# A change to a kernel

A Trainium2 kernel in Tile for eight cores. Each change is traced through the code before it is run; then its result is given, and at the end why.

## The reference

~~~python
import numpy as np
import jax
import jax.numpy as jnp
def _softmax(x, axis=-1):
    return jax.nn.softmax(x, axis=axis)
def _gelu(x):
    return jax.nn.gelu(x, approximate=True)
def _silu(x):
    return jax.nn.silu(x)
def _sigmoid(x):
    return jax.nn.sigmoid(x)
def _layernorm(x, axis=-1, eps=1e-5):
    m = jnp.mean(x, axis=axis, keepdims=True)
    v = jnp.var(x, axis=axis, keepdims=True)
    return (x - m) / jnp.sqrt(v + eps)
def _scatter_add(tgt, idx, src, axis=0):
    return tgt.at[idx].add(src)
def _segment_sum(src, seg, n):
    return jax.ops.segment_sum(src, seg, n)
kernel_name = 'mk_conv_seq_d1_conv_nhwc256_79adce'
def setup_float32(seed: int = 0):
    np.random.seed(seed)
    _w = jnp.asarray
    def _rec_inputs():
        import jax
        import jax.numpy as jnp
        _gk = jax.random.key(0)
        x = -0.0002928 + 1 * jax.random.normal(jax.random.fold_in(_gk, 1), (4, 64, 64, 256), jnp.float32)
        return x
    x = _rec_inputs()
    def _L0_conv_setup():
        import jax, jax.numpy as jnp
        import numpy as np
        key = jax.random.key(0)
        ks = jax.random.split(key, 8)
        B, W, H, C = (4, 64, 64, 256)
        C2 = C // 2
        s = 0.05
        x = jax.random.normal(ks[0], (B, W, H, C), dtype=jnp.float32)
        Wq = jax.random.normal(ks[1], (C, C2), dtype=jnp.float32) * s
        bq = jax.random.normal(ks[2], (C2,), dtype=jnp.float32) * s
        Wk = jax.random.normal(ks[3], (C, C2), dtype=jnp.float32) * s
        bk = jax.random.normal(ks[4], (C2,), dtype=jnp.float32) * s
        Wv = jax.random.normal(ks[5], (C, C), dtype=jnp.float32) * s
        bv = jax.random.normal(ks[6], (C,), dtype=jnp.float32) * s
        gamma = jnp.array([0.5], dtype=jnp.float32)
        return {'x': x, 'Wq': Wq, 'bq': bq, 'Wk': Wk, 'bk': bk, 'Wv': Wv, 'bv': bv, 'gamma': gamma}
    _L0_conv_all = _L0_conv_setup()
    _L0_conv_in = {k: v for k, v in _L0_conv_all.items() if k in ('Wq', 'bq', 'Wk', 'bk', 'Wv', 'bv', 'gamma', )}
    del _L0_conv_all
    return {
        "x": x,
        "L0_conv_Wq": _L0_conv_in["Wq"],
        "L0_conv_bq": _L0_conv_in["bq"],
        "L0_conv_Wk": _L0_conv_in["Wk"],
        "L0_conv_bk": _L0_conv_in["bk"],
        "L0_conv_Wv": _L0_conv_in["Wv"],
        "L0_conv_bv": _L0_conv_in["bv"],
        "L0_conv_gamma": _L0_conv_in["gamma"],
    }
def reference_float32(x, L0_conv_Wq, L0_conv_bq, L0_conv_Wk, L0_conv_bk, L0_conv_Wv, L0_conv_bv, L0_conv_gamma):
    import jax
    import jax.numpy as jnp
    def _L0_conv_ref(x, Wq, bq, Wk, bk, Wv, bv, gamma):
        import jax, jax.numpy as jnp
        import numpy as np
        B, W, H, C = x.shape
        N = W * H
        q = jnp.einsum('bwhc,cd->bwhd', x, Wq) + bq
        k = jnp.einsum('bwhc,cd->bwhd', x, Wk) + bk
        v = jnp.einsum('bwhc,cd->bwhd', x, Wv) + bv
        pq = q.reshape(B, -1, N)
        pk = k.reshape(B, -1, N)
        pv = v.reshape(B, -1, N)
        energy = jnp.einsum('bcn,bcm->bnm', pq, pk)
        attention = jax.nn.softmax(energy, axis=-1)
        out = jnp.einsum('bcm,bnm->bcn', pv, attention)
        out = out.reshape(B, W, H, C)
        return gamma * out + x
    def _gn(v, G=32, eps=1e-5):
        B_, H_, W_, C_ = v.shape
        g = v.reshape(B_, H_, W_, G, C_ // G)
        m = jnp.mean(g, axis=(1, 2, 4), keepdims=True)
        s = jnp.var(g, axis=(1, 2, 4), keepdims=True)
        return ((g - m) / jnp.sqrt(s + eps)).reshape(v.shape)
    def _ln_c(v, eps=1e-6):
        m = jnp.mean(v, axis=-1, keepdims=True)
        s = jnp.var(v, axis=-1, keepdims=True)
        return (v - m) / jnp.sqrt(s + eps)
    def _ln_t(v, eps=1e-5):
        m = jnp.mean(v, axis=-1, keepdims=True)
        s = jnp.var(v, axis=-1, keepdims=True)
        return (v - m) / jnp.sqrt(s + eps)
    def _to_tokens(v):
        B_, H_, W_, C_ = v.shape
        return v.reshape(B_, H_ * W_, C_)
    def _from_tokens(t, like):
        return t.reshape(like.shape)
    x = _L0_conv_ref(x, L0_conv_Wq, L0_conv_bq, L0_conv_Wk, L0_conv_bk, L0_conv_Wv, L0_conv_bv, L0_conv_gamma)
    return x
def setup_inputs():
    return {k: jnp.asarray(v).astype(jnp.bfloat16) for k, v in setup_float32(0).items()}
def reference(**inputs):
    out = reference_float32(**{k: v.astype(jnp.float32) for k, v in inputs.items()})
    return jax.tree.map(lambda v: v.astype(jnp.bfloat16), out)
~~~

## The kernel

This version passes the check below.

~~~python
from concourse import bass, masks, mybir
from concourse import replica_groups as RG
from concourse.libnrt import PhysicalAddress
F32 = mybir.dt.float32
I32 = mybir.dt.int32
BF16 = mybir.dt.bfloat16
ACTF = mybir.ActivationFunctionType
ALU = mybir.AluOpType
AX = mybir.AxisListType
ET = mybir.EngineType
CHUNKS = [(0, 512), (512, 512), (1024, 512), (1536, 256), (1792, 256)]
NP = 19
SUMLAG = 4
S_MIN = 2.0**-80
S_MAX = 2.0**100
def input_shard_spec():
    return {"x": (("core_a", "core_b"), None, None, None)}
def _peer(arm, r):
    base = arm.logical - arm.logical % 8
    me = RG.logical_to_physical_core_id(arm.logical, arm.node_id_4)
    to = RG.logical_to_physical_core_id(base + r, arm.node_id_4)
    pa = PhysicalAddress.from_phys(to)
    mask = RG.get_dma_mask_from_physical(me, to)
    return dict(pid=pa.pnc, routing_id=arm.pa.rid, dma_engine_mask=mask)
def _n_engines(arm, src, dst):
    base = arm.logical - arm.logical % 8
    a = RG.logical_to_physical_core_id(base + src, arm.node_id_4)
    b = RG.logical_to_physical_core_id(base + dst, arm.node_id_4)
    return bin(RG.get_dma_mask_from_physical(a, b)).count("1")
def kernel(tc, ins, outs):
    nc = tc.nc
    x, out = ins["x"], outs[0]
    xf = x[:, :, :, :].flatten()
    nch = len(CHUNKS)
    h_v = nc.vector.partition_id() % 2
    h_a = nc.scalar.partition_id() % 2
    with (
        tc.sbuf_pool(name="const", bufs=1) as cp,
        tc.sbuf_pool(name="work", bufs=1) as wp,
        tc.psum_pool(name="ps", bufs=2) as pp,
    ):
        ones = cp.tile([128, 512], BF16, name="ones")
        nc.vector.memset(ones[:], 1.0)
        one1 = cp.tile([1, 1], F32, name="one1")
        nc.vector.memset(one1[:], 1.0)
        ident = cp.tile([128, 128], BF16, name="ident")
        masks.make_identity(nc, ident[:])
        xl = cp.tile([128, 2, 8, 256], BF16, name="xl")
        xsrc = xf.rearrange("(c g k j e) -> c g k j e", c=128, g=2, k=2, j=8)
        xr = cp.tile([128, 2, 2, 1024], BF16, name="xr")
        xrsrc = xf.rearrange("(c g a k e) -> c g a k e", c=128, g=2, a=2, k=2)
        wqk = cp.tile([128, 2, 256], BF16, name="wqk")
        wv = cp.tile([128, 2, 256], BF16, name="wv")
        bqk = cp.tile([128, 256], BF16, name="bqk")
        bvt = cp.tile([128, 2], BF16, name="bvt")
        gam = cp.tile([128, 1], BF16, name="gam")
        bvf = cp.tile([128, 2], F32, name="bvf")
        gamf = cp.tile([128, 1], F32, name="gamf")
        tiny = cp.tile([128, 1], F32, name="tiny")
        nc.gpsimd.memset(tiny[:], 1e-35)
        sh = cp.tile([128, 1], F32, name="sh")
        for arm in tc.SwitchCoreId([ET.SP], n=128):
            k = arm.logical % 2
            for g in range(2):
                for q in range(2):
                    nc.sync.dma_start(
                        out=xl[:, g, 4 * q : 4 * q + 4, :], in_=xsrc[:, g, k, 4 * q : 4 * q + 4, :]
                    )
            nc.sync.dma_start(out=wv[:], in_=ins["L0_conv_Wv"][:, :].rearrange("(k p) d -> p k d", p=128))
        nc.scalar.dma_start(out=wqk[:, :, 0:128], in_=ins["L0_conv_Wq"][:, :].rearrange("(k p) d -> p k d", p=128))
        nc.scalar.dma_start(out=wqk[:, :, 128:256], in_=ins["L0_conv_Wk"][:, :].rearrange("(k p) d -> p k d", p=128))
        nc.scalar.dma_start(out=bqk[:, 128:256], in_=ins["L0_conv_bk"][:].partition_broadcast(128))
        nc.gpsimd.dma_start(out=bqk[:, 0:128], in_=ins["L0_conv_bq"][:].partition_broadcast(128))
        nc.gpsimd.dma_start(
            out=bvt[:], in_=ins["L0_conv_bv"][:].rearrange("(k p) -> p k", p=128), allow_slow_non_contiguous=True
        )
        nc.gpsimd.dma_start(out=gam[:], in_=ins["L0_conv_gamma"][:].partition_broadcast(128))
        tl = cp.tile([1, 1], F32, name="tl")
        nc.scalar.activation(out=tl[:], in_=one1[:], func=ACTF.Exp)
        xT = cp.tile([128, 2, 2, 8, 128], BF16, name="xT")
        Q = cp.tile([128, 16, 128], BF16, name="Q")
        Ks = cp.tile([128, 128], BF16, name="Ks")
        Kall = cp.tile([128, 2, 2, 8, 128], BF16, name="Kall")
        Vq = [cp.tile([128, 2, 4, 2, 256], BF16, name=f"V{q}") for q in range(2)]
        wl = CHUNKS[-1][1]
        units = [(ci, 0, 2, 0, CHUNKS[ci][1]) for ci in range(nch - 2)]
        units += [(nch - 2, g, 1, 0, CHUNKS[-2][1]) for g in range(2)]
        units += [(nch - 1, g, 1, 0, wl) for g in range(2)]
        recv = [cp.tile([128, 8, gn, cw], BF16, name=f"recv{i}") for i, (_, _, gn, _, cw) in enumerate(units)]
        Kt = Kall[:, :, :, :, :].rearrange("c g h j d -> c (g h j) d")
        lim = cp.tile([128, 16], F32, name="lim")
        flag = cp.tile([128, 16], BF16, name="flag")
        fall = cp.tile([128, 8, 16], BF16, name="fall")
        fint = cp.tile([128, 1], I32, name="fint")
        def vt(rho):
            h, j, e = rho // 16, rho % 16 // 2, rho % 2
            return Vq[j // 4][:, h, j % 4, e, :]
        Qf = Q[:].rearrange("c j d -> c (j d)")
        ov = ovs = out[:, :, :, :].rearrange("b w h c -> b (w h c)").rearrange(
            "b (c g a k n) -> c b k g a n", c=128, g=2, a=2, k=2
        )
        with tc.collective(
            replica_groups=[list(range(8))],
            shared_outs=[Kall[:], Vq[0][:], Vq[1][:], fall[:]] + [t[:] for t in recv],
            sems=5 + len(units),
        ) as cc, tc.manual_schedule(engines={ET.PE, ET.DVE, ET.Activation}):
            def ps_e(shape, dt=F32):
                return pp.tile(shape, dt, name="e", tag="e", bufs=2)
            def ps_a(shape, dt=F32):
                return pp.tile(shape, dt, name="a", tag="a", bufs=2)
            warm = ps_e([128, 512])
            for i in range(8):
                nc.tensor.matmul(warm[:], lhsT=ones[:, 0:128], rhs=ones[:], start=True, stop=True)
            def tr(q, g):
                dst = xT[:, :, g, 4 * q : 4 * q + 4, :]
                parts = [(ps_e, 0, 2), (ps_a, 2, 2)] if q == 0 and g == 0 else [(ps_a, 0, 4)]
                for alloc, j0, nj in parts:
                    ps = alloc([128, nj, 2, 128], BF16)
                    for j in range(nj):
                        for k in range(2):
                            nc.tensor.transpose(
                                out=ps[:, j, k, :],
                                in_=xl[:, g, 4 * q + j0 + j, k * 128 : (k + 1) * 128],
                                identity=ident[:],
                            )
                    s, d = ps[:].rearrange("p j k c -> p k j c"), dst[:, :, j0 : j0 + nj, :]
                    if alloc is ps_e:
                        nc.vector.tensor_copy(out=d, in_=s)
                    else:
                        nc.scalar.copy(out=d, in_=s)
            bb = bqk[:].rearrange("c (a d) -> c a d", a=2)
            def proj(ps, g, js, c0, c1):
                for i, j in enumerate(js):
                    for k in range(2):
                        nc.tensor.matmul(
                            ps[:, i, :],
                            lhsT=xT[:, k, g, j, :],
                            rhs=wqk[:, k, c0:c1],
                            start=k == 0,
                            stop=k == 1,
                        )
            def kput(ps, g, j0, nj):
                nc.vector.tensor_tensor(
                    out=Kall[:, g, bass.ds(h_v, 1), j0 : j0 + nj, :].rearrange("c o j d -> c (o j) d"),
                    in0=ps,
                    in1=bb[:, 1:2, :].to_broadcast([128, nj, 128]),
                    op=ALU.add,
                )
            def qput(ps, g, q):
                i0 = g * 8 + 4 * q
                nc.vector.tensor_tensor(
                    out=Q[:, i0 : i0 + 4, :], in0=ps, in1=bb[:, 0:1, :].to_broadcast([128, 4, 128]), op=ALU.add
                )
            def qproj(g, q):
                ps = ps_a([128, 4, 128])
                proj(ps, g, range(4 * q, 4 * q + 4), 0, 128)
                qput(ps[:], g, q)
            def vproj(jp, e, dve=False):
                ps = ps_a([128, 2, 256])
                for jj in range(2):
                    for k in range(2):
                        nc.tensor.matmul(
                            ps[:, jj, :],
                            lhsT=wv[:, k, e * 128 : (e + 1) * 128],
                            rhs=xT[:, k, :, 2 * jp + jj, :],
                            start=k == 0,
                            stop=k == 1,
                        )
                jl = 2 * jp % 4
                dst = Vq[jp // 2][:, bass.ds(h_v if dve else h_a, 1), jl : jl + 2, e, :].rearrange(
                    "p o j c -> p (o j) c"
                )
                if dve:
                    nc.vector.tensor_scalar(
                        out=dst, in0=ps[:], scalar1=bvf[:, e : e + 1], scalar2=None, op0=ALU.add
                    )
                else:
                    nc.scalar.activation(out=dst, in_=ps[:], func=ACTF.Identity, bias=bvt[:, e : e + 1])
            def send_k(g):
                for arm in tc.SwitchCoreId([ET.Pool], n=128):
                    r = arm.logical % 8
                    cc.remote_dma(Kall[:, g, r % 2], Kall[:, g, r % 2], remote_sem=cc.sems[g], **_peer(arm, r ^ 1))
                    cc.wait_inc(cc.sems[g], _n_engines(arm, r ^ 1, r), acquire=[Kall[:, g, 1 - r % 2]])
            def send_v(q):
                for arm in tc.SwitchCoreId([ET.Pool], n=128):
                    r = arm.logical % 8
                    v = Vq[q]
                    cc.remote_dma(v[:, r % 2], v[:, r % 2], remote_sem=cc.sems[2 + q], **_peer(arm, r ^ 1))
                    if q:
                        for a in range(2):
                            nc.gpsimd.dma_start(out=xr[:, :, a, :], in_=xrsrc[:, :, a, r % 2, :])
                    cc.wait_inc(cc.sems[2 + q], _n_engines(arm, r ^ 1, r), acquire=[v[:, 1 - r % 2]])
            mx = wp.tile([128, 1], BF16, name="mx")
            m1 = wp.tile([1, 1], BF16, name="m1")
            nshift = cp.tile([128, 1], F32, name="nshift")
            tr(0, 0)
            ps = ps_e([128, 4, 256])
            proj(ps[:, 0:2, :], 0, range(2), 0, 256)
            tr(1, 0)
            proj(ps[:, 2:4, :], 0, range(2, 4), 0, 256)
            kput(ps[:, :, 128:256], 0, 0, 4)
            qput(ps[:, :, 0:128], 0, 0)
            nc.vector.tensor_tensor(out=Ks[:], in0=ps[:, 0, 128:256], in1=bb[:, 1, :], op=ALU.add)
            tr(0, 1)
            tr(1, 1)
            ps = ps_e([128, 4, 128])
            proj(ps, 0, range(4, 8), 128, 256)
            kput(ps[:], 0, 4, 4)
            send_k(0)
            pse = ps_a([128, 512])
            nc.tensor.matmul(pse[:], lhsT=Ks[:], rhs=Qf[:, 0:512], start=True, stop=True)
            nc.vector.reduce_max(out=mx[:], in_=pse[:], axis=AX.X)
            ps = ps_e([128, 8, 128])
            proj(ps[:, 0:4, :], 1, range(4), 128, 256)
            vproj(0, 0)
            proj(ps[:, 4:8, :], 1, range(4, 8), 128, 256)
            psm = ps_a([1, 128], BF16)
            nc.tensor.transpose(out=psm[:], in_=mx[:], identity=ident[:])
            kput(ps[:, 0:4, :], 1, 0, 4)
            nc.vector.reduce_max(out=m1[:], in_=psm[:], axis=AX.X)
            kput(ps[:, 4:8, :], 1, 4, 4)
            send_k(1)
            vproj(0, 1)
            psb = ps_a([128, 1])
            nc.tensor.matmul(psb[:], lhsT=ones[0:1, 0:128], rhs=m1[:], start=True, stop=True)
            nc.vector.tensor_scalar(out=sh[:], in0=psb[:], scalar1=-2.0, scalar2=80.0, op0=ALU.mult, op1=ALU.add)
            nc.vector.tensor_scalar(out=nshift[:], in0=psb[:], scalar1=-1.0, scalar2=16.0, op0=ALU.mult, op1=ALU.add)
            nc.vector.tensor_tensor(out=nshift[:], in0=nshift[:], in1=sh[:], op=ALU.min)
            nc.vector.tensor_copy(out=bvf[:], in_=bvt[:])
            nc.vector.tensor_copy(out=gamf[:], in_=gam[:])
            fill = [
                lambda: vproj(1, 0),
                lambda: (vproj(1, 1, True), send_v(0)),
                lambda: vproj(2, 0, True),
                lambda: vproj(2, 1, True),
                lambda: vproj(3, 0, True),
                lambda: (vproj(3, 1, True), send_v(1)),
                lambda: qproj(0, 1),
                lambda: qproj(1, 0),
                lambda: qproj(1, 1),
            ]
            steps = []
            for ci, (n0, w) in enumerate(CHUNKS):
                T = 1024 // w
                for t in range(0, 32, T):
                    steps.append((ci, n0, w, T, t))
            P, acc, acs, pair, rinv = {}, {}, {}, {}, {}
            sfin = {}
            todo = []
            def emit_e(i):
                ci, n0, w, T, t = steps[i]
                ps = ps_e([128, T, w])
                for u in range(T):
                    nc.tensor.matmul(ps[:, u, :], lhsT=Kt[:, t + u, :], rhs=Qf[:, n0 : n0 + w], start=True, stop=True)
                p = wp.tile([128, T, w], BF16, name="p", tag="p", bufs=NP)
                nc.scalar.activation(out=p[:], in_=ps[:], func=ACTF.Exp, bias=nshift[:, 0:1], scale=1.0)
                P[i] = p
                if t // T % 2:
                    todo.append((i + (4 if i < 12 else 0), i))
            def fold(cur, m, w, dt):
                while m > 1:
                    m //= 2
                    nxt = wp.tile([128, m, w], dt, name="part", tag=f"part{m}{dt}", bufs=1)
                    nc.vector.tensor_tensor(out=nxt[:], in0=cur[:, 0:m, :], in1=cur[:, m : 2 * m, :], op=ALU.add)
                    cur = nxt
                return cur
            def emit_adds(i):
                ci, n0, w, T, t = steps[i]
                j = t // T
                p = P[i]
                pr = wp.tile([128, T, w], BF16, name="pr", tag="pr", bufs=2)
                nc.vector.tensor_tensor(out=pr[:], in0=P[i - 1][:], in1=p[:], op=ALU.add)
                if j == 1:
                    pair[ci] = pr
                    return
                if j == 3:
                    acs[ci] = wp.tile([128, T, w], F32, name="acs", tag="acs", bufs=2)
                src = pair[ci] if j == 3 else acs[ci]
                if ci == nch - 1 and t + T >= 32 - 2 * T:
                    if t + T < 32:
                        nc.vector.tensor_tensor(out=acs[ci][:], in0=src[:], in1=pr[:], op=ALU.add)
                        early = fold(acs[ci], T, w, F32)
                        acs[ci] = early
                    else:
                        late = fold(pr, T, w, BF16)
                        sb = wp.tile([128, 1, w], BF16, name="fold", tag="fold1", bufs=2)
                        nc.vector.tensor_tensor(out=sb[:], in0=src[:], in1=late[:], op=ALU.add)
                        sfin[i + 4] = (ci, sb, w)
                    return
                nc.vector.tensor_tensor(out=acs[ci][:], in0=src[:], in1=pr[:], op=ALU.add)
                if t + T == 32:
                    cur, m = acs[ci], T
                    while m > 1:
                        m //= 2
                        nxt = wp.tile([128, m, w], BF16 if m == 1 else F32, name="fold", tag=f"fold{m}", bufs=2)
                        nc.vector.tensor_tensor(out=nxt[:], in0=cur[:, 0:m, :], in1=cur[:, m : 2 * m, :], op=ALU.add)
                        cur = nxt
                    sfin[i + 4] = (ci, cur, w)
            def emit_sum(ci, sb, w):
                ps = ps_e([128, 2, 512])
                nc.tensor.matmul(ps[:, 0, 0:w], lhsT=ones[:, 0:128], rhs=sb[:, 0, :], start=True, stop=True)
                nb, b0 = w // 128, CHUNKS[ci][0] // 128
                for b in range(nb):
                    nc.tensor.matmul(
                        ps[:, 1, b : b + 1], lhsT=sb[:, 0, b * 128 : (b + 1) * 128], rhs=ones[:, 0:1],
                        start=True, stop=True,
                    )
                s = wp.tile([128, w], F32, name="s", tag="s", bufs=2)
                nc.scalar.activation(out=s[:], in_=ps[:, 0, 0:w], func=ACTF.Identity, bias=tiny[:, 0:1])
                nc.scalar.copy(out=lim[:, b0 : b0 + nb], in_=ps[:, 1, 0:nb])
                r = wp.tile([128, w], F32, name="rinv", tag="rinv", bufs=2)
                nc.vector.reciprocal(out=r[:], in_=s[:])
                rinv[ci] = r
                if ci == nch - 1:
                    send_flag()
            def send_flag():
                ok = wp.tile([128, 2, 16], F32, name="ok")
                nc.vector.tensor_scalar(out=ok[:, 0, :], in0=lim[:], scalar1=S_MIN, scalar2=None, op0=ALU.is_ge)
                nc.vector.tensor_scalar(out=ok[:, 1, :], in0=lim[:], scalar1=S_MAX, scalar2=None, op0=ALU.is_le)
                okm = wp.tile([128, 1], F32, name="okm")
                nc.vector.tensor_reduce(out=okm[:], in_=ok[:], axis=AX.XY, op=ALU.min)
                nc.vector.tensor_scalar(
                    out=flag[:], in0=okm[:].to_broadcast([128, 16]), scalar1=0.5, scalar2=None, op0=ALU.is_lt
                )
                sem = cc.sems[4 + len(units)]
                cc.remote_dma_broadcast_einops(fall[:], flag[:], remote_sem=sem, repeat="R p f -> S p R f")
                cc.wait_inc(sem, 16, acquire=[fall[:]])
            def finish_unit(ui):
                ci, g0, gn, c0, w = units[ui]
                n0 = CHUNKS[ci][0] + c0
                rc = recv[ui]
                o = wp.tile([128, gn, w], F32, name="o", tag="o", bufs=2)
                nc.vector.scalar_tensor_tensor(
                    out=o[:], in0=acc[ci, g0, c0][:, g0 : g0 + gn, c0 : c0 + w], scalar=gam[:, 0:1],
                    in1=rinv[ci][:, c0 : c0 + w].unsqueeze(1).to_broadcast([128, gn, w]),
                    op0=ALU.mult, op1=ALU.mult,
                )
                a0, nn = n0 // 1024, n0 % 1024
                nc.vector.tensor_tensor(
                    out=rc[:, 0], in0=o[:], in1=xr[:, g0 : g0 + gn, a0, nn : nn + w], op=ALU.add
                )
                final = ui >= len(units) - 2
                for arm in tc.SwitchCoreId([ET.Pool, ET.SP] + ([ET.Activation] if final else []), n=128):
                    r = arm.logical % 8
                    if r != 0:
                        cc.remote_dma(rc[:, r], rc[:, 0], remote_sem=cc.sems[4 + ui], **_peer(arm, 0))
                    else:
                        cc.wait_inc(
                            cc.sems[4 + ui],
                            sum(_n_engines(arm, s, 0) for s in range(1, 8)),
                            acquire=[rc[:, 1:8]],
                        )
                        for g in range(gn):
                            for k in range(2):
                                eng = nc.scalar if final and k else nc.sync
                                eng.dma_start(
                                    out=ov[:, :, k, g0 + g, a0, nn : nn + w],
                                    in_=rc[:, :, g, :].rearrange("c (b k) n -> c b k n", k=2)[:, :, k, :],
                                )
            av = []
            for ui, (ci, g0, gn, c0, cw) in enumerate(units):
                av += [(i, ui) for i, s in enumerate(steps) if s[0] == ci]
            def emit_av(a):
                i, ui = av[a]
                ci, g0, gn, c0, cw = units[ui]
                T, t = steps[i][3], steps[i][4]
                if t == 0:
                    acc[ci, g0, c0] = ps_a([128, 2, 512])
                for u in range(T):
                    for g in range(g0, g0 + gn):
                        nc.tensor.matmul(
                            acc[ci, g0, c0][:, g, c0 : c0 + cw],
                            lhsT=vt(t + u)[:, g * 128 : (g + 1) * 128],
                            rhs=P[i][:, u, c0 : c0 + cw],
                            start=(t + u == 0),
                            stop=(t + u == 31),
                        )
                if t + T == 32:
                    finish_unit(ui)
            n = len(steps)
            a = done = 0
            def advance(to):
                nonlocal a, done
                while a < len(av) and done < to:
                    done += units[av[a][1]][2] * units[av[a][1]][4] / (2 * CHUNKS[units[av[a][1]][0]][1])
                    emit_av(a)
                    a += 1
            for i in range(n):
                emit_e(i)
                if i in sfin:
                    emit_sum(*sfin.pop(i))
                if i < len(fill):
                    fill[i]()
                while todo and todo[0][0] <= i:
                    emit_adds(todo.pop(0)[1])
                lag = 5 if i < 12 else 6 if i < 22 else 7 if i < 32 else 8 if i < 42 else 9
                advance(i + 1 - lag)
            advance(n - 9 + SUMLAG)
            emit_sum(*sfin.popitem()[1])
            advance(n)
            fm = wp.tile([128, 1], BF16, name="fm")
            nc.vector.tensor_reduce(out=fm[:], in_=fall[:], axis=AX.XY, op=ALU.max)
            psf = ps_e([1, 1])
            nc.tensor.matmul(psf[:], lhsT=fm[:], rhs=ones[:, 0:1], start=True, stop=True)
            nc.vector.tensor_scalar(out=fint[0:1, :], in0=psf[:], scalar1=0.5, scalar2=None, op0=ALU.is_gt)
        redo = nc.values_load(
            fint[0:1, 0:1], min_val=0, max_val=1, skip_runtime_bounds_check_because="a comparison's 0 or 1"
        )
        with tc.If(redo > 0):
            every = nc.dram_tensor("every", [8, 128, 2, 2048], BF16)
            so = xl[:].rearrange("c g j (u d) -> c g (j u) d", d=128)
            Kf = Kall[:].rearrange("c g h j d -> c (g h j d)")
            xv = xr[:].rearrange("c g a (i d) -> c g (a i) d", d=128)
            with tc.For_i(0, 16, 1) as i:
                qd = wp.tile([128, 128], BF16, name="qd")
                nc.vector.tensor_copy(out=qd[:], in_=Q[:, bass.ds(i, 1), :].rearrange("c o d -> c (o d)"))
                mxs = wp.tile([128, 4], F32, name="mxs")
                sums = wp.tile([128, 4], F32, name="sums")
                nmax = wp.tile([128, 1], F32, name="nmax")
                tot = wp.tile([128, 1], F32, name="tot")
                pn = [wp.tile([128, 1024], BF16, name="p", tag="p", bufs=NP) for _ in range(4)]
                def energies(k):
                    ps = pp.tile([128, 2, 512], F32, name="e", tag="e", bufs=2)
                    for u in range(2):
                        m0 = k * 1024 + u * 512
                        nc.tensor.matmul(ps[:, u, :], lhsT=qd[:], rhs=Kf[:, m0 : m0 + 512], start=True, stop=True)
                    return ps
                for k in range(4):
                    nc.vector.tensor_reduce(out=mxs[:, k : k + 1], in_=energies(k)[:], axis=AX.XY, op=ALU.max)
                nc.vector.tensor_reduce(out=tot[:], in_=mxs[:], axis=AX.X, op=ALU.max)
                nc.vector.tensor_scalar(out=nmax[:], in0=tot[:], scalar1=-1.0, scalar2=None, op0=ALU.mult)
                for k in range(4):
                    nc.scalar.activation(
                        out=pn[k][:], in_=energies(k)[:].rearrange("p u m -> p (u m)"), func=ACTF.Exp,
                        bias=nmax[:, 0:1], scale=1.0, accum_out=sums[:, k : k + 1],
                    )
                rs = wp.tile([128, 1], F32, name="rs")
                nc.vector.tensor_reduce(out=tot[:], in_=sums[:], axis=AX.X, op=ALU.add)
                nc.vector.reciprocal(out=rs[:], in_=tot[:])
                for k in range(4):
                    nc.vector.tensor_scalar(
                        out=pn[k][:], in0=pn[k][:], scalar1=rs[:, 0:1], scalar2=None, op0=ALU.mult
                    )
                av = pp.tile([128, 2, 512], F32, name="a", tag="a", bufs=2)
                for k in range(4):
                    tp = pp.tile([128, 8, 128], BF16, name="e", tag="e", bufs=2)
                    for u in range(8):
                        nc.tensor.transpose(out=tp[:, u, :], in_=pn[k][:, u * 128 : (u + 1) * 128], identity=ident[:])
                    pt = wp.tile([128, 8, 128], BF16, name="p", tag="p", bufs=NP)
                    nc.scalar.copy(out=pt[:], in_=tp[:])
                    for u in range(8):
                        rho = 8 * k + u
                        for g in range(2):
                            nc.tensor.matmul(
                                av[:, g, 0:128],
                                lhsT=vt(rho)[:, g * 128 : (g + 1) * 128],
                                rhs=pt[:, u, :],
                                start=rho == 0,
                                stop=rho == 31,
                            )
                ag = wp.tile([128, 2, 128], F32, name="ag")
                nc.vector.tensor_scalar(
                    out=ag[:], in0=av[:, :, 0:128], scalar1=gamf[:, 0:1], scalar2=None, op0=ALU.mult
                )
                nc.vector.tensor_tensor(
                    out=so[:, :, bass.ds(i, 1), :].rearrange("c g o d -> c g (o d)"),
                    in0=ag[:],
                    in1=xv[:, :, bass.ds(i, 1), :].rearrange("c g o d -> c g (o d)"),
                    op=ALU.add,
                )
            sf = so.rearrange("c g i d -> c g (i d)")
            with tc.collective(replica_groups=[list(range(8))], shared_outs=[every[:]], sems=1) as c2:
                c2.remote_dma_broadcast_einops(
                    every[:], sf, remote_sem=c2.sems[0], repeat="R c g n -> S R c g n"
                )
                c2.wait_inc(c2.sems[0], 16, acquire=[every[:]])
            ea = every[:].rearrange("r c g (a n) -> r c g a n", a=2)
            for r in range(8):
                for g in range(2):
                    nc.gpsimd.dma_start(
                        out=ovs[:, r // 2, r % 2, g, :, :], in_=ea[r, :, g, :, :]
                    )
~~~

## The check

Each version is built for the chip and then run in the instruction-level simulator with its race detector on. The run must end, and the outputs must be finite and agree with the reference within bounds. A version can fail by a data race, a semaphore race, a deadlock, NaN or inf, wrong values, a read of memory that it has not written, or a refusal by the build. The simulator fills memory that was never written with NaN and refuses most reads of bytes that still belong to an earlier tile. Tile gives a tile its slot at its first write; tiles of one tag take their slots in the order in which the code first writes them, while other ready work may be reordered; a deadlock over slots is found when the kernel is built.

## Change 1, to the kernel above

~~~diff
--- before.py
+++ after.py
@@ -32,8 +32,6 @@
     x, out = ins["x"], outs[0]
     xf = x[:, :, :, :].flatten()
     nch = len(CHUNKS)
-    h_v = nc.vector.partition_id() % 2
-    h_a = nc.scalar.partition_id() % 2
     with (
         tc.sbuf_pool(name="const", bufs=1) as cp,
         tc.sbuf_pool(name="work", bufs=1) as wp,
@@ -141,7 +139,7 @@
                         )
             def kput(ps, g, j0, nj):
                 nc.vector.tensor_tensor(
-                    out=Kall[:, g, bass.ds(h_v, 1), j0 : j0 + nj, :].rearrange("c o j d -> c (o j) d"),
+                    out=Kall[:, g, 0, j0 : j0 + nj, :],
                     in0=ps,
                     in1=bb[:, 1:2, :].to_broadcast([128, nj, 128]),
                     op=ALU.add,
@@ -167,9 +165,7 @@
                             stop=k == 1,
                         )
                 jl = 2 * jp % 4
-                dst = Vq[jp // 2][:, bass.ds(h_v if dve else h_a, 1), jl : jl + 2, e, :].rearrange(
-                    "p o j c -> p (o j) c"
-                )
+                dst = Vq[jp // 2][:, 0, jl : jl + 2, e, :]
                 if dve:
                     nc.vector.tensor_scalar(
                         out=dst, in0=ps[:], scalar1=bvf[:, e : e + 1], scalar2=None, op0=ALU.add
@@ -179,17 +175,17 @@
             def send_k(g):
                 for arm in tc.SwitchCoreId([ET.Pool], n=128):
                     r = arm.logical % 8
-                    cc.remote_dma(Kall[:, g, r % 2], Kall[:, g, r % 2], remote_sem=cc.sems[g], **_peer(arm, r ^ 1))
-                    cc.wait_inc(cc.sems[g], _n_engines(arm, r ^ 1, r), acquire=[Kall[:, g, 1 - r % 2]])
+                    cc.remote_dma(Kall[:, g, 1], Kall[:, g, 0], remote_sem=cc.sems[g], **_peer(arm, r ^ 1))
+                    cc.wait_inc(cc.sems[g], _n_engines(arm, r ^ 1, r), acquire=[Kall[:, g, 1]])
             def send_v(q):
                 for arm in tc.SwitchCoreId([ET.Pool], n=128):
                     r = arm.logical % 8
                     v = Vq[q]
-                    cc.remote_dma(v[:, r % 2], v[:, r % 2], remote_sem=cc.sems[2 + q], **_peer(arm, r ^ 1))
+                    cc.remote_dma(v[:, 1], v[:, 0], remote_sem=cc.sems[2 + q], **_peer(arm, r ^ 1))
                     if q:
                         for a in range(2):
                             nc.gpsimd.dma_start(out=xr[:, :, a, :], in_=xrsrc[:, :, a, r % 2, :])
-                    cc.wait_inc(cc.sems[2 + q], _n_engines(arm, r ^ 1, r), acquire=[v[:, 1 - r % 2]])
+                    cc.wait_inc(cc.sems[2 + q], _n_engines(arm, r ^ 1, r), acquire=[v[:, 1]])
             mx = wp.tile([128, 1], BF16, name="mx")
             m1 = wp.tile([1, 1], BF16, name="m1")
             nshift = cp.tile([128, 1], F32, name="nshift")
~~~

### Trace

1. The diff, hunk by hunk.
 - Hunk 1 removes `h_v` and `h_a`, the registers holding partition id modulo 2.
 - Hunk 2: `kput` writes `Kall[:, g, 0, j0 : j0 + nj, :]` instead of the slot of the core's own parity.
 - Hunk 3: `vproj` writes `Vq[jp // 2][:, 0, jl : jl + 2, e, :]` instead of the parity slot.
 - Hunk 4: `send_k` sends slot 0 to the peer's slot 1 and acquires slot 1. `send_v` does the same on `sems[2 + q]`. Semaphores, counts, tags, PSUM tiles and buffer sizes stay as they were.

2. Names. Do any uses of `h_v` or `h_a` remain? The printed uses were in `kput` and `vproj`, and both are rewritten. The slow path's `bass.ds` calls use `i`. No name is left dangling.

3. Shapes. `Kall` is [128, 2, 2, 8, 128], so `[:, g, 0, j0:j0+4, :]` is [128, 4, 128]. That equals `ps[:, :, 128:256]` and the broadcast bias. `Vq` is [128, 2, 4, 2, 256]. For jp = 3, `jl` = 6 % 4 = 2 and dst is [128, 2, 256] with a step of 512 elements over j, equal to `ps`. The outputs are SBUF bf16 with PSUM inputs on VectorE or ScalarE. `kput` has one PSUM tensor and one SBUF tensor, within the PSUM page's limit of one PSUM tensor input for VectorE. The operands are legal.

4. Are slots 0 and 1 both filled before they are read? For g = 0, `kput(ps[:, :, 128:256], 0, 0, 4)` and `kput(ps[:], 0, 4, 4)` fill j 0..7 of slot 0 before `send_k(0)`. For g = 1 the two `kput` calls of 4 come before `send_k(1)`. For V, q = 0 needs jp 0 and 1, each with e 0 and 1: `vproj(0,0)`, `vproj(0,1)`, `vproj(1,0)` and `vproj(1,1,True)` precede `send_v(0)`. jp 2 and 3 precede `send_v(1)`. Slot 1 arrives from the peer under `acquire=[Kall[:, g, 1]]` and `acquire=[v[:, 1]]`. Every byte read has a writer.

5. Can the peer's write race with a local access? The peer writes only slot 1, and local engines write only slot 0. Local reads of slot 1 (`Kt[:, t + u, :]`, `vt`) follow the acquire. The outgoing transfer reads slot 0, which nothing rewrites. The removed parity slices carried no wait that the fixed slots need. No new race appears.

6. Semaphores. `cc.sems[g]` still receives one remote transfer, with count `_n_engines(arm, r ^ 1, r)`. The sender r ^ 1 uses the mask for its pair with r, as before. Each core sends and then waits, so there is no cycle: both sends precede both waits.

7. What tokens does a slot hold? The load is `xf.rearrange("(c g k j e) -> c g k j e", c=128, g=2, k=2, j=8)` with k = the core's parity. So token = 32c + 16g + 8k + j. After the change, slot 0 is the core's own k, and slot 1 is 1 - k. On an even core slot s holds k = s, as before. On an odd core slot s holds k = 1 - s. A softmax over keys does not mind their order, provided K and V are permuted alike. Are they?

8. K side. The projected keys have 128 channels, reshaped to (128, 4096). The flat index is token*128 + d, so row c = token // 32 and m = (16g + 8k + j)*128 + d. The key block of 128 is therefore 16g + 8k + j. The code reads `"c g h j d -> c (g h j) d"`, index 16g + 8h + j. On an odd core h = 1 - k, so index t holds true key block t with bit 3 flipped, t xor 8.

9. V side. The values have 256 channels, reshaped to (256, 4096). The flat index is token*256 + ch, with 16 tokens to a row: the row is 2c + g and m = (8k + j)*256 + ch. The block of 128 is 16k + 2j + e with e = ch // 128. `vt` has `h, j, e = rho // 16, rho % 16 // 2, rho % 2`, index 16h + 2j + e. On an odd core index t holds true value block t with bit 4 flipped, t xor 16.

10. Hand run of an odd core (r = 1), first chunk, T = 1024 / 512 = 2.
 - Trip t = 0: `Kt[:, 0]` is g 0, slot 0, j 0, with k = 1, so true key block 8. `vt(0)` is slot 0, j 0, e 0, with k = 1, so true value block 16. `emit_av` multiplies `P[i][:, 0, ...]`, the weights of block 8, by values of block 16.
 - Middle, t = 14, u = 0: keys are g 0, slot 1, j 6, k = 0, true block 6. Values are h 0, j 7, e 0, k = 1, true block 30. Mismatch.
 - Last, t + u = 31: keys are g 1, slot 1, j 7, k = 0, true block 23. Values are h 1, j 7, e 1, k = 0, true block 15. Mismatch.
 t xor 8 and t xor 16 never agree, so all 32 blocks are mispaired on odd cores.

11. Even core (r = 0): slot 0 is k = 0, and slot 1 is the peer's slot 0, k = 1. Both maps are the identity, so its output stays right.

12. Does anything downstream undo this? The row sums in `emit_sum` add all blocks, so denominators are correct and order-free. `lim` and the flag see the same sums, so this change gives the slow path no reason to be taken. That path also uses `Kf` in storage order with `vt(rho)`, so it would mispair too. `finish_unit` only scales and adds x. Nothing reorders V.

13. Size of the error. q and k entries have spread about sqrt(256)*0.05 = 0.8, so energies spread about 0.64*sqrt(128), near 7. The softmax over 4096 keys is peaked on few keys, and wrong values replace the right ones. v is about 0.8 and gamma is 0.5, so errors of some tenths on outputs of size about 1 are expected in half of the result. The numerical bound is not printed, but this is far above bf16 rounding. The numbers stay finite.

14. Ranking. No build fault, race, wait fault or unwritten read was found in the changed lines. The certain fault is that moving the core half to a fixed slot flips bit 3 of K's block index but bit 4 of V's on odd cores. The forecast is a run that ends with finite, wrong outputs from cores 1, 3, 5 and 7.

Verdict before the run: it gives wrong values (chance of passing: 3 in 100).

### Result

The version gave wrong values.

~~~text
AssertionError: relative error 2.821072e-01 > 2e-2
assert 0.2821072163762578 < 0.02
~~~

## Trying a fix

Steps 8 to 10 found it: on odd cores K is stored t xor 8 and V t xor 16, hence relative error 2.821072e-01 against 2e-2. Exchanging K's g halves and V's j halves there makes both t xor 24, keeping own halves in slot 0.

~~~diff
--- before.py
+++ after.py
@@ -33,4 +33,6 @@
     xf = x[:, :, :, :].flatten()
     nch = len(CHUNKS)
+    pos_v = [nc.vector.partition_id() % 2, (nc.vector.partition_id() + 1) % 2]
+    pos_a = [nc.scalar.partition_id() % 2, (nc.scalar.partition_id() + 1) % 2]
     with (
         tc.sbuf_pool(name="const", bufs=1) as cp,
@@ -80,5 +82,5 @@
         Ks = cp.tile([128, 128], BF16, name="Ks")
         Kall = cp.tile([128, 2, 2, 8, 128], BF16, name="Kall")
-        Vq = [cp.tile([128, 2, 4, 2, 256], BF16, name=f"V{q}") for q in range(2)]
+        Vall = cp.tile([128, 2, 2, 4, 2, 256], BF16, name="Vall")
         wl = CHUNKS[-1][1]
         units = [(ci, 0, 2, 0, CHUNKS[ci][1]) for ci in range(nch - 2)]
@@ -93,5 +95,5 @@
         def vt(rho):
             h, j, e = rho // 16, rho % 16 // 2, rho % 2
-            return Vq[j // 4][:, h, j % 4, e, :]
+            return Vall[:, j // 4, h, j % 4, e, :]
         Qf = Q[:].rearrange("c j d -> c (j d)")
         ov = ovs = out[:, :, :, :].rearrange("b w h c -> b (w h c)").rearrange(
@@ -100,5 +102,5 @@
         with tc.collective(
             replica_groups=[list(range(8))],
-            shared_outs=[Kall[:], Vq[0][:], Vq[1][:], fall[:]] + [t[:] for t in recv],
+            shared_outs=[Kall[:], Vall[:], fall[:]] + [t[:] for t in recv],
             sems=5 + len(units),
         ) as cc, tc.manual_schedule(engines={ET.PE, ET.DVE, ET.Activation}):
@@ -140,5 +142,5 @@
             def kput(ps, g, j0, nj):
                 nc.vector.tensor_tensor(
-                    out=Kall[:, g, 0, j0 : j0 + nj, :],
+                    out=Kall[:, bass.ds(pos_v[g], 1), 0, j0 : j0 + nj, :].rearrange("c o j d -> c (o j) d"),
                     in0=ps,
                     in1=bb[:, 1:2, :].to_broadcast([128, nj, 128]),
@@ -166,5 +168,6 @@
                         )
                 jl = 2 * jp % 4
-                dst = Vq[jp // 2][:, 0, jl : jl + 2, e, :]
+                pos = (pos_v if dve else pos_a)[jp // 2]
+                dst = Vall[:, bass.ds(pos, 1), 0, jl : jl + 2, e, :].rearrange("p o j c -> p (o j) c")
                 if dve:
                     nc.vector.tensor_scalar(
@@ -176,15 +179,14 @@
                 for arm in tc.SwitchCoreId([ET.Pool], n=128):
                     r = arm.logical % 8
-                    cc.remote_dma(Kall[:, g, 1], Kall[:, g, 0], remote_sem=cc.sems[g], **_peer(arm, r ^ 1))
-                    cc.wait_inc(cc.sems[g], _n_engines(arm, r ^ 1, r), acquire=[Kall[:, g, 1]])
+                    cc.remote_dma(Kall[:, 1 - g, 1], Kall[:, g, 0], remote_sem=cc.sems[g], **_peer(arm, r ^ 1))
+                    cc.wait_inc(cc.sems[g], _n_engines(arm, r ^ 1, r), acquire=[Kall[:, 1 - g, 1]])
             def send_v(q):
                 for arm in tc.SwitchCoreId([ET.Pool], n=128):
                     r = arm.logical % 8
-                    v = Vq[q]
-                    cc.remote_dma(v[:, 1], v[:, 0], remote_sem=cc.sems[2 + q], **_peer(arm, r ^ 1))
+                    cc.remote_dma(Vall[:, 1 - q, 1], Vall[:, q, 0], remote_sem=cc.sems[2 + q], **_peer(arm, r ^ 1))
                     if q:
                         for a in range(2):
                             nc.gpsimd.dma_start(out=xr[:, :, a, :], in_=xrsrc[:, :, a, r % 2, :])
-                    cc.wait_inc(cc.sems[2 + q], _n_engines(arm, r ^ 1, r), acquire=[v[:, 1]])
+                    cc.wait_inc(cc.sems[2 + q], _n_engines(arm, r ^ 1, r), acquire=[Vall[:, 1 - q, 1]])
             mx = wp.tile([128, 1], BF16, name="mx")
             m1 = wp.tile([1, 1], BF16, name="m1")
@@ -203,5 +205,4 @@
             proj(ps, 0, range(4, 8), 128, 256)
             kput(ps[:], 0, 4, 4)
-            send_k(0)
             pse = ps_a([128, 512])
             nc.tensor.matmul(pse[:], lhsT=Ks[:], rhs=Qf[:, 0:512], start=True, stop=True)
@@ -216,4 +217,5 @@
             nc.vector.reduce_max(out=m1[:], in_=psm[:], axis=AX.X)
             kput(ps[:, 4:8, :], 1, 4, 4)
+            send_k(0)
             send_k(1)
             vproj(0, 1)
@@ -227,9 +229,9 @@
             fill = [
                 lambda: vproj(1, 0),
-                lambda: (vproj(1, 1, True), send_v(0)),
+                lambda: vproj(1, 1, True),
                 lambda: vproj(2, 0, True),
                 lambda: vproj(2, 1, True),
                 lambda: vproj(3, 0, True),
-                lambda: (vproj(3, 1, True), send_v(1)),
+                lambda: (vproj(3, 1, True), send_v(0), send_v(1)),
                 lambda: qproj(0, 1),
                 lambda: qproj(1, 0),
~~~

Even cores keep the natural order. On odd cores both `Kt[t]` and `vt(t)` then hold true block t xor 24, in both paths, since each send goes to the peer's opposite half. Both halves are written before either is sent, so no run-time write follows a send, and all of `Vall` is produced before the first value matmul. The total space is unchanged. The remaining risk is how the build treats the register expression or the merged shared tile; it is moderate. Chance of passing: 82 in 100.

The patched version passed the check.

The run confirms that equal permutations of K and V cure the fault (the patched version was not run on a chip), and own halves stay in slot 0. The patch gives up having no run-time index on these writes, and it issues `send_k(0)` only after the K projections of g = 1, and `send_v(0)` only after the V projections of jp 2 and 3. As these sends are written, the code needs that order: they name a position, and on an odd core position 0 is written only by `kput` with g = 1 and by `vproj` with jp 2 and 3. No run tried the earlier place. The forecast's "in both paths" rests on the code: the slow path was not seen to run.

## Why change 1 failed

The rule comes from the code alone: a sum over keys may take them in any order, but `P[i][:, u, ...]` and `vt(t + u)` must name the same block on each core. Before the change the parity slot protected this: slot h held k = h on every core, so both index maps were the identity. A chip would compute the same wrong pairing.

The trace in hindsight. Steps 8 and 9 decided it, and step 10 checked it; the recount agrees: blocks 8 and 16 at t = 0, 6 and 30 at 14, 23 and 15 at 31. Step 6 is false in "Each core sends and then waits": by default `cc.wait_inc` executes nothing and holds no engine; later accesses to the acquired buffers wait. The result settles step 13's open bound: it is 2e-2, and the error is about 14 times that. Step 11's claim that even cores stay right and step 12's on the slow path rest on the code; no run shows them apart. In the patched version the equal maps come from writing to `pos_v` and `pos_a` and sending to the peer's position 1 - g or 1 - q.

To carry over. When a change stores halves by own and peer instead of by parity, write out the global block that each storage index holds on an odd core, for K and for V, and check that the two permutations are equal, since here the half is bit 3 of one index and bit 4 of the other.
